# A change to a kernel

A Trainium2 kernel in raw Bass. Each change is traced through the code before it is run; then its result is given, and at the end why.

## The inputs

The reference program's inputs, by name, type and shape:

~~~text
x: float32 [16, 128, 160, 160]
L0_conv_proj_w: float32 [64, 128]
L0_conv_dw1_w3: float32 [64, 1, 3, 3]
L0_conv_dw1_b3: float32 [64]
L0_conv_dw1_w5: float32 [64, 1, 5, 5]
L0_conv_dw1_b5: float32 [64]
L0_conv_dw2_w7: float32 [64, 1, 7, 7]
L0_conv_dw2_b7: float32 [64]
L0_conv_dw2_w9: float32 [64, 1, 9, 9]
L0_conv_dw2_b9: float32 [64]
L0_conv_dw2_w11: float32 [64, 1, 11, 11]
L0_conv_dw2_b11: float32 [64]
L0_conv_att1_w: float32 [2, 64]
L0_conv_att1_b: float32 [2]
L0_conv_att2_w: float32 [3, 64]
L0_conv_att2_b: float32 [3]
L0_conv_sp_w: float32 [2, 2, 7, 7]
L0_conv_sp_b: float32 [2]
~~~

## The kernel

This version passes the check below. Parts that the changes do not touch are left out, as marked.

~~~python
from contextlib import ExitStack
import concourse.bass as bass
from concourse import mybir
ALU = mybir.AluOpType
ACT = mybir.ActivationFunctionType
AX = mybir.AxisListType
F32 = mybir.dt.float32
I32 = mybir.dt.int32
H = W = 160
PIX = H * W
C, C2 = 128, 64
K1 = (3, 5)
K2 = (7, 9, 11)
Q1 = 4
RIN1, ROUT1 = 32, 28
NB1 = 6
T1 = W // Q1
TO1 = T1 + 1
N1 = NB1 * TO1
J1 = 11
WB1 = 8 * RIN1
G = 4
NG = C2 // G
WH = W // 2
FW = 16
NF = WH // FW
NFS = NB1 * NF
XCR = 3
MAPS_AFTER = 5
RR, CC = 6, 10
PB = RR * CC
BR, BK = 9, 6
NPHS = (5, 4)
SL = 270
SLO = 243
TY, TJ = 23, 20
WS2 = 360
SHIFTS = ((0, 0), (-1, 0), (1, 0), (0, 1), (-1, 1), (1, 1))
NT = 27
NU2 = 5
ROWS2 = 18
NU1 = 16
PX1 = 80
SPB = 40
W1B = 5
MEAN_STEPS, ROUTE_STEPS = 17, 30
AFTER = {0: (("f1", 0),), 1: (("gt", 0), ("f1", 1)), 2: (("f2", 0), ("f1", 2)), 3: (("f2", 1), ("f1", 3)),
         4: (("f2", 2), ("f1", 4)), 5: (("f2", 3), ("f1", 5)), 6: (("f2", 4), ("f1", 6)),
         7: (("f1", 7),), 8: (("f1", 8),), 9: (("f1", 9),), 10: (("f1", 10),),
         11: (("f1", 11),), 12: (("f1", 12), ("f1", 13)), 13: (("f1", 14),), 14: (("f1", 15),), 15: ()}
AFTER_LAST = {0: (("gt", 0), ("f1", 0), ("f2", 0)), 1: (("f1", 1), ("f1", 2), ("f2", 1)), 2: (("f1", 3), ("f1", 4), ("f2", 2)),
              3: (("f1", 5), ("f1", 6), ("f2", 3)), 4: (("f1", 7), ("f1", 8), ("f2", 4))}
AFTER_LAST.update({g: (("f1", g + 4),) for g in range(5, 12)})
AFTER_LAST.update({g: () for g in range(12, 16)})
def conv_block(nc, x, proj_w, w1, b1, w2, b2, att1_w, att1_b, att2_w, att2_b, sp_w, sp_b, out):
    B = x.shape[0]
    ctx = ExitStack()
    with ctx:
        def sb(name, shape, dt=F32):
            return ctx.enter_context(nc.sbuf_tensor(name, shape, dt))
        def sem(name):
            return ctx.enter_context(nc.semaphore(name))
        def dram(name, shape, dt=F32):
            return nc.dram_tensor(name, shape, dt).ap()
        pad1_d = dram("pad1_d", (2 * C2 * J1, 64))
        padsp_d = dram("padsp_d", (28, 128))
        band1_d = dram("band1_d", (RIN1, 2, C2, J1 * 32))
        bandsp_d = dram("bandsp_d", (48, 28, 64))
        tab2_d = dram("tab2_d", (3, C2, TJ, TY * CC))
        w2_d = dram("w2_d", (3, 64, C2, WS2))
        bias_d = dram("bias_d", (2, C2))
        nat_d = dram("nat_d", (B, H, W, C2))
        strip_d = dram("strip_d", (3, BK, 54, 30 * C2))
        map1_d = dram("map1_d", (B, 2, 168, W))
        map2_d = dram("map2_d", (B, 2, 168, W))
        gate_d = dram("gate_d", (B, 168, W))
        X = sb("X", [128, NB1, TO1, C2])
        L = sb("L", [128, SL * C2])
        RX = sb("RX", [128, 15680])
        RA, RE, RO, RS = RX[:, 0:5120], RX[:, 5120:10240], RX[:, 10240:15360], RX[:, 15360:15680]
        xsb = [t.rearrange("p (i w) -> p i w", w=W) for t in (RE, RO)]
        w2t = [RA[:, 720 * j:720 * j + 720].rearrange("p (c z) -> p c z", c=2) for j in range(4)]
        binf = [RA[:, 2880 + 1080 * q:2880 + 1080 * q + 1080] for q in range(2)]
        xc = [RA[:, 512 * q:512 * q + 512] for q in range(XCR)]
        Mt = RA[0:NT, 1536:3696].rearrange("p (m z) -> p m z", m=2)
        nat1 = RA[:, 1536:2496]
        m1 = RA[:, 3696:4336].rearrange("p (b w) -> p b w", b=4)
        Xf = X[:, :, :, :].rearrange("p b t c -> p (b t c)")
        at = [[t[0:PX1, 1280 * q:1280 * q + 1280].rearrange("p (r j c) -> p r j c", r=2, j=10) for q in range(2)] for t in (RA, Xf)]
        pr = [[t[0:PX1, 2560 + 1280 * q:2560 + 1280 * q + 1280] for q in range(2)] for t in (RA, Xf)]
        xf = [RE[:, 0:ROWS2 * W], RO[:, 0:ROWS2 * W]]
        MM = sb("MM", [128, 1464])
        w1t = [t.rearrange("p (c z) -> p c z", c=2) for t in [RE[:, 2880 + 704 * j:2880 + 704 * j + 704] for j in range(3)]
               + [MM[:, 704 * j:704 * j + 704] for j in range(2)]]
        xa = [[t[:, 800 * q:800 * q + 800] for q in range(3)] for t in (RX[:, 13120:15520], Xf[:, 5120:7520])]
        sg = RO[64:64 + SPB, 0:1280].rearrange("p (o n) -> p o n", o=2)
        Gt = RO[0:NT, 0:1080]
        Gp = RO[0:NT, 1080:2232].rearrange("p (f z) -> p f z", f=9)
        Lc = L[:, :].rearrange("p (n c) -> p n c", c=C2)
        ident = sb("ident", [128, 128])
        wsp = sb("wsp", [128, 7, 128])
        minc = sb("minc", [128, 4, W + 6])
        M1 = MM[:, 0:492].rearrange("p (m z) -> p m z", m=2)
        M2 = MM[:, 492:978].rearrange("p (m z) -> p m z", m=2)
        M2a = MM[:, 978:1464].rearrange("p (m z) -> p m z", m=2)
        mask = sb("mask", [32, 18])
        G1 = sb("G1", [PX1, NU1, 2, 10])
        G2s = sb("G2s", [128, SL])
        wn1 = sb("wn1", [C2, 34])
        projt = sb("projt", [C, C2])
        a1t = sb("a1t", [C2, 2])
        a2t = sb("a2t", [C2, 3])
        b1n = sb("b1n", [C2, 2])
        b2n = sb("b2n", [C2, 3])
        attb = sb("attb", [1, 5])
        spbt = sb("spbt", [128, 2])
        bias1 = sb("bias1", [128, C2])
        part = sb("part", [128, NB1, 6])
        stats = sb("stats", [128, 5, 5])
        psx = sb("psx", [C2, 5, 5])
        srow = sb("srow", [C2, 5, 5])
        swin = sb("swin", [C2, 5, 5])
        wmul = sb("wmul", [C2, 25 + 9])
        pooled = sb("pooled", [C2, 3])
        lg = sb("lg", [1, 32])
        idx = sb("idx", [1, 4], I32)
        tab2 = L[0:C2, 0:3 * TJ * TY * CC].rearrange("p (v j y u) -> p v j y u", v=3, j=TJ, y=TY)
# ... lines 128 to 133 left out
        psA = [ctx.enter_context(nc.psum_tensor(f"psA{i}", [128, 512], F32)) for i in range(2)]
        psB = [ctx.enter_context(nc.psum_tensor(f"psB{i}", [128, 512], F32)) for i in range(2)]
        psC = [ctx.enter_context(nc.psum_tensor(f"psC{i}", [128, 512], F32)) for i in range(4)]
# ... lines 137 to 200 left out
        g2_ready = sem("g2_ready")
        att2_gated = sem("att2_gated")
        f2_mm = sem("f2_mm")
        f2_add = sem("f2_add")
        xf_loaded = [sem(f"xf_loaded{i}") for i in range(2)]
        out2_stored = [sem(f"out2_stored{i}") for i in range(2)]
        at_loaded = [sem(f"at_loaded{i}") for i in range(2)]
# ... lines 208 to 213 left out
        XA = (6, 5, 5)
        NZ = 12
        ST1, SST, LND, MP2 = 16 * 24, 16 * 18, 16 * 24, 16 * 12
        def wait(eng, s, value):
            if isinstance(value, int) and value <= 0:
                return
            eng.wait_ge(s, value)
        def wait_alone(eng, s, value):
            if isinstance(value, int) and value <= 0:
                return
            eng.wait_ge(s, value)
            eng.sem_inc(waits_met)
        def repeat(eng, lo, hi, body, written=0):
            for i in range(lo, min(lo + written, hi)):
                body(i)
            if lo + written < hi:
                with eng.Fori(lo + written, hi) as i:
                    body(i)
        class Turn:
            def __init__(self, s):
# ... lines 234 to 240 left out
                self.also = fixed and s == B
                self.after = AFTER_LAST if fixed and s == B + 1 else AFTER
                self.conv2 = not fixed or 1 <= s <= B
                self.next = not fixed or s + 1 < B
                self.first = 1 if fixed and s <= 1 else 0
        def samples(eng, body):
            for s in range(4):
                body(Turn(s))
            with eng.Fori(4, B - 1) as s:
                body(Turn(s))
            for s in range(B - 1, B + 2):
                body(Turn(s))
        def neg_step(ap, count):
            return bass.AP(ap.tensor, ap.offset, [list(ap.ap[0]), [-1, count]])
        def view(ap, offset, dims):
            return bass.AP(ap.tensor, ap.offset + offset, [list(ap.ap[0])] + [list(d) for d in dims])
        def wait_x(eng, s, b):
            eng.wait_ge(x_loaded[b % 2], 16 * (3 * s + b // 2 + 1))
        def w1_count(s, pair):
            return 16 * ((7 if pair % W1B < 2 else 6) * s + pair // W1B + 1)
        def late(n):
            return 1 if isinstance(n, int) and n >= B - 3 else 0
        def xa_count(n, u):
            return 32 * (XA[u % 3] * n + u // 3 + 1)
        def xf_count(m, u):
            return X2[u % 2] * m + (32 * (u // 2 + 1) if u < 4 else 80)
        def row_groups(r):
            return ((0, 48), (48, 6 if r == 0 else 5))
        block = ctx.enter_context(nc.Block())
        @block.sync
        def _(sp):
            with nc.allow_non_contiguous_dma(reason="small weights, once"):
                o = 0
                for n, w in enumerate((*w1, *w2)):
                    kk = w.shape[2] * w.shape[3]
                    src = w.rearrange("c a h w -> c (a h w)")
# ... lines 277 to 291 left out
                for v in range(2):
                    sp.dma_start(bias_d[v:v + 1, :], bass.AP(b1[v].tensor, 0, [[C2, 1], [1, C2]])).then_inc(s_wnat, 16)
            def expand(band, pad, rows, n, width, done):
                sp.dma_start(bass.AP(band.tensor, 0, [[width, n], [n * width, rows], [1, width]]),
                             bass.AP(pad.tensor, width - 1, [[2 * width, n], [-1, rows], [1, width]])).then_inc(done, 16)
            sp.wait_ge(pad1_stored, 16)
            expand(band1_d, pad1_d, RIN1, 2 * C2 * J1, 32, s_band1)
# ... lines 299 to 330 left out
            def load_maps(m):
                wait_alone(sp, map2_stored, MP2 * (m + 1))
                wait_alone(sp, sp_mm, 2 * m)
                for k in range(2):
                    sp.dma_start(minc[64 * k:64 * k + 48, :, 3:3 + W],
                                 bass.AP(map2_d.tensor, m * (2 * 168 * W) + k * 168 * W, [[W, 48], [SPB * W, 4], [1, W]])
                                 ).then_inc(min_loaded, 16)
            def load_xf(m, u):
                for par in range(2 if u < 4 else 1):
                    n = min(ROWS2, H - 36 * u - 18 * par)
                    sp.dma_start(xf[u % 2][64 * par:64 * par + 64, 0:n * W],
                                 x[m, C2:C, 36 * u + 18 * par:36 * u + 18 * par + n, :].rearrange("c h w -> c (h w)")
                                 ).then_inc(xf_loaded[u % 2], 16)
            def store_xf(m, u):
                sp.wait_ge(f2_add, 45 * m + 9 * (u + 1))
                for par in range(2 if u < 4 else 1):
                    n = min(ROWS2, H - 36 * u - 18 * par)
                    sp.dma_start(out[m, C2:C, 36 * u + 18 * par:36 * u + 18 * par + n, :].rearrange("c h w -> c (h w)"),
                                 xf[u % 2][64 * par:64 * par + 64, 0:n * W]).then_inc(out2_stored[u % 2], 16)
            def load_gate(m):
                wait_alone(sp, gate_sum, m + 1)
                sp.dma_start(gate_d[m, 0:H, :].rearrange("(b i) w -> i b w", i=SPB),
                             sg[:, 0, :].rearrange("p (b w) -> p b w", w=W)).then_inc(gate_stored, 16)
                wait_alone(sp, gate_stored, 16 * (m + 1))
                for cg in range(2):
                    for k in range(3):
                        n = 10 if (cg, k) == (1, 2) else 30
                        src = bass.AP(gate_d.tensor, m * (168 * W) + 90 * cg + 30 * k, [[18 * W, BR], [W, 18], [1, n]])
                        dst = Gt[k:NT:3, 540 * cg:540 * cg + 540].rearrange("p (r j) -> p r j", j=30)[:, :, 0:n]
                        sp.dma_start(dst, src).then_inc(g2_loaded, 16)
            def land(s, bc):
                for p, po, r, lo, hi in ((0, 0, 0, 0, 192), (1, 0, 0, 192, 320), (1, 128, 1, 0, 64), (2, 0, 1, 64, 256)):
                    src = bass.AP(strip_d.tensor, (p * BK + bc) * 54 * 1920 + po, [[192, PB], [6 * 1920, BR], [1, hi - lo]])
                    sp.dma_start(Lc[64 * r:64 * r + PB].rearrange("p (n f) c -> p n (f c)", f=5)[:, BR * bc:BR * bc + BR, lo:hi],
                                 src).then_inc(landed, 16)
            def store_att1(s):
                wait_alone(sp, conv1_evac, 32 * (s + 1))
                for b in range(NB1):
                    n = min(ROUT1, H - ROUT1 * b)
                    for k in range(Q1):
                        t0, j = (1 if k < 2 else 0), (k + 2) % 4
                        dst = bass.AP(nat_d.tensor, s * (PIX * C2) + (ROUT1 * b * W + j) * C2, [[W * C2, n], [Q1 * C2, T1], [1, C2]])
                        sp.dma_start(dst, X[32 * k:32 * k + n, b, t0:t0 + T1, :]).then_inc(att1_stored, 16)
# ... lines 374 to 387 left out
            def load_g1(m):
                wait_alone(sp, pr_ready, 16 * m)
                sp.dma_start(G1[:, :, :, :].rearrange("p u r j -> p (u r) j"),
                             bass.AP(gate_d.tensor, m * (168 * W), [[10, PX1], [800, 32], [1, 10]])).then_inc(g1_loaded, 16)
            def turn(t):
                s, m = t.s, t.m
                if t.two:
# ... lines 395 to 402 left out
                    if t.conv2:
                        wait_alone(sp, strip_stored, SST * s)
                    for u in range(NU2):
                        store_xf(m, u)
                        if t.conv2:
                            land(s - 1, u)
                        if u < 3:
                            wait_alone(sp, out2_stored[u % 2], xf_count(m, u))
                            load_xf(m, u + 2)
                    if t.conv2:
# ... lines 413 to 430 left out
        def _(pool):
# ... lines 432 to 448 left out
            def load_x(s, b):
# ... lines 450 to 457 left out
                else:
                    wait_alone(pool, x_summed, jb - 1)
                    wait_alone(pool, proj_mm, NF * (jb - 1))
                lo, hi = max(0, ROUT1 * b - 2), min(H, ROUT1 * b + 30)
                i0 = lo - (ROUT1 * b - 2)
                pool.dma_start(xsb[b % 2][:, i0:i0 + hi - lo, :], x[s, :, lo:hi, :]).then_inc(x_loaded[b % 2], 16)
            def zero_rows(s, b):
                jb = s * NB1 + b
                if b == 0:
                    wait_alone(pool, conv1_mm, 32 * s)
                    wait_alone(pool, out2_stored[0], X2[0] * (s - 2))
                else:
                    wait_alone(pool, x_summed, jb - 1)
                    wait_alone(pool, proj_mm, NF * (jb - 1))
                rows = slice(0, 2) if b == 0 else slice(H - (ROUT1 * b - 2), RIN1)
                nc.gpsimd.memset(xsb[b % 2][:, rows, :], 0.0).then_inc(x_zeroed, 1)
                wait_alone(pool, x_zeroed, 2 * s + (1 if b == 0 else 2))
            load_x(0, 0)
            load_x(0, 1)
            def zero(dst, parts, times, n):
                pool.dma_start(dst, view(minc[0:parts, :, :], 0, [[0, times], [1, n]])).then_inc(s_zeroed, 16)
# ... lines 479 to 490 left out
            def set_ones():
                pool.wait_ge(tab2_stored, 16)
                nc.gpsimd.memset(L[:, :], 1.0).then_inc(s_ones, 1)
                pool.wait_ge(s_ones, 1)
            def double_w2(k, h, j):
                wait_alone(pool, w2_loaded[j], 16 * (k * 8 + h + 1))
                nc.gpsimd.tensor_copy(w2t[j][64:128, :, :], w2t[j][0:64, :, :]).then_inc(w2_doubled, 1)
            def store_map1(s):
                wait_alone(pool, nat1_ready, s + 1)
                for m in range(2):
                    v = nat1[64 + 32 * m:64 + 32 * m + 28, :].rearrange("p (b w) -> p b w", w=W)
                    d = map1_d[s, m, 3:3 + 140, :].rearrange("(b i) w -> i b w", i=ROUT1)
                    pool.dma_start(d, v[:, 0:5, :]).then_inc(map1_stored, 16)
                    pool.dma_start(map1_d[s, m, 143:163, :], v[0:20, 5, :]).then_inc(map1_stored, 16)
            def load_at(n, u):
                pool.dma_start(at[late(n)][u % 2].rearrange("p r j c -> p r (j c)"),
                               bass.AP(nat_d.tensor, n * (PIX * C2) + u * (10 * W * C2), [[10 * C2, PX1], [5 * W * C2, 2], [1, 640]])
                               ).then_inc(at_loaded[u % 2], 16)
            def load_xa(n, u):
                for k in range(2):
                    src = bass.AP(x.tensor, n * (C * PIX) + u * (10 * W) + 5 * W * k, [[PIX, C2], [1, 800]])
                    pool.dma_start(xa[late(n)][u % 3][64 * k:64 * k + 64, :], src).then_inc(xa_loaded[u % 3], 16)
            def store_xa(n, u):
                wait_alone(pool, f1_add, 32 * n + 2 * u + 2)
                for k in range(2):
                    dst = bass.AP(out.tensor, n * (C * PIX) + u * (10 * W) + 5 * W * k, [[PIX, C2], [1, 800]])
                    pool.dma_start(dst, xa[late(n)][u % 3][64 * k:64 * k + 64, :]).then_inc(out1_stored[u % 3], 16)
# ... lines 518 to 533 left out
            def piece1(n, u):
                if u < NU1 - 2:
                    wait_alone(pool, pr_ready, 16 * n + u + 1)
                    load_at(n, u + 2)
                    wait_alone(pool, out1_stored[(u + 2) % 3], xa_count(n, u + 2) - 32)
                    load_xa(n, u + 2)
                store_xa(n, u)
            def turn(t):
# ... lines 542 to 549 left out
                if t.one:
                    begin1(t, n)
                    for u in range(NU1):
                        piece1(n, u)
                if t.also:
# ... lines 555 to 563 left out
                if t.also:
                    for g in range(NG):
                        piece1(n + 1, g)
                        if g < NG - 2:
                            for p in range(2):
                                double_w2(k, (g + 2) // 2, 2 * (g % 2) + p)
                elif t.conv2:
                    def pairs(h):
                        for j in range(4):
                            double_w2(k, h, j)
# ... lines 574 to 584 left out
        def _(act):
# ... lines 586 to 594 left out
            def drain(s, f, n):
                act.wait_ge(proj_mm, n + 1)
                wait(act, turn_mm, n - XCR + 1)
                nc.scalar.activation(xc[f % XCR], psA[f % 2][:, :], ACT.Identity).then_inc(xc_ready, 1)
            def evac_proj(s, f, n):
                b, k = divmod(f, NF)
                act.wait_ge(turn_mm, n + 1)
                dst = X[:, b, 0:T1, :].rearrange("p (v t) c -> p t v c", v=2)[:, 4 * k:4 * k + 4, :, :]
                nc.scalar.activation(dst, psB[f % 2][:, :].rearrange("p (t v c) -> p t v c", t=4, v=2),
                                     ACT.Identity).then_inc(proj_evac, 1)
            def project(s):
                n0 = NFS * s
                if isinstance(s, int) and s == 0:
                    act.wait_ge(pads_stored, 16 * 5)
                drain(s, 0, n0)
                wait_alone(act, red1_steps, s)
                wait_alone(act, att1_stored, ST1 * s)
                for f in range(1, NFS):
                    drain(s, f, n0 + f)
                    evac_proj(s, f - 1, n0 + f - 1)
                evac_proj(s, NFS - 1, n0 + NFS - 1)
            def load_w1(pair, v1):
                act.dma_start(w1t[pair % W1B][0:32, :, :].rearrange("p c z -> p (c z)"),
                              band1_d[:, v1, 2 * pair:2 * pair + 2, :].rearrange("p c z -> p (c z)")).then_inc(w1_loaded[pair % W1B], 16)
            def widen_w1(s, pair):
                t = w1t[pair % W1B]
                wait_alone(act, w1_loaded[pair % W1B], w1_count(s, pair))
                nc.scalar.activation(t[32:64, :, 32:352], t[0:32, :, 0:320], ACT.Identity).then_inc(w1_steps, 1)
            def double_w1(s, pair):
                t = w1t[pair % W1B]
                wait_alone(act, w1_steps, 32 * s + pair + 1)
                nc.scalar.activation(t[64:128, :, 96:352], t[0:64, :, 32:288], ACT.Identity).then_inc(w1_ready, 1)
            def evac_conv1(s, pair):
                for ch in range(2):
                    c = 2 * pair + ch
                    ins = nc.scalar.activation(X[:, :, :, c:c + 1].rearrange("p b t c -> p (b t c)"),
                                               psA[pair % 2][:, ch * N1:(ch + 1) * N1], ACT.Identity, bias=bias1[:, c:c + 1])
                ins.then_inc(conv1_evac, 1)
            def sigmoids(m):
                wait_alone(act, out2_stored[1], X2[1] * m)
                wait_alone(act, x_summed, NB1 * min(m + 3, B) if isinstance(m, int) else NB1 * (m + 3))
                for hf in range(2):
                    act.wait_ge(sp_mm, 2 * m + hf + 1)
                    for o in range(2):
                        ins = nc.scalar.activation(sg[:, o, 320 * hf:320 * hf + 320], psB[hf][64 * o:64 * o + SPB, 0:320],
                                                   ACT.Sigmoid, bias=spbt[64 * o:64 * o + SPB, o:o + 1])
                    ins.then_inc(sig_done, 1)
            def load_w2(pair, j, v2):
                act.dma_start(w2t[j][0:64, :, :].rearrange("p c z -> p (c z)"),
                              w2_d[v2, :, bass.ds(2 * pair, 2), :].rearrange("p c z -> p (c z)")).then_inc(w2_loaded[j], 16)
            def bring(g, q):
                nc.scalar.activation(binf[q].rearrange("p (c f n) -> p c f n", c=G, f=5),
                                     Lc[:, :, bass.ds(g * G, G)].rearrange("p (n f) c -> p c f n", f=5),
                                     ACT.Identity).then_inc(bin_ready, 1)
            def evac_conv2(g, p):
                for r in range(2):
                    nq = 3 * NPHS[r]
                    src = psC[2 * p + r][0:124, 0:18 * nq].rearrange("p (c q b) -> p b q c", c=2, b=BR)
                    dst = Lc[0:124, :, bass.ds(g * G + 2 * p, 2)].rearrange("p (u q t) c -> p u q t c", q=NT, t=2)
                    for par in range(2):
                        ins = nc.scalar.activation(dst[:, 0:NU2 - par, 15 * r:15 * r + nq, par, :], src[:, par:BR:2, :, :], ACT.Identity)
                ins.then_inc(conv2_evac, 1)
            def turn(t):
# ... lines 658 to 662 left out
                if t.new:
# ... lines 664 to 676 left out
                    wait_alone(act, bias_loaded, 16 * (s + 1))
                for g in range(NG):
                    if t.new:
                        for pair in (2 * g, 2 * g + 1):
# ... lines 681 to 686 left out
                            if pair + 2 < 32:
                                double_w1(s, pair + 2)
                    if g == NG - 2 and t.conv2:
                        wait_alone(act, map1_stored, 64 * s)
                        if t.two:
# ... lines 692 to 704 left out
                    def groups(h, more=True):
                        for q in range(2):
                            if more or q == 0:
                                bring(2 * h + q + 1, 1 - q)
                            for p in range(2):
                                pair = 4 * h + 2 * q + p
                                wait_alone(act, conv2_mm, k * 32 + pair + 1)
                                if more:
                                    load_w2(pair + 4, 2 * q + p, v2)
                                evac_conv2(2 * h + q, p)
# ... lines 715 to 718 left out
        def _(pe):
# ... lines 720 to 732 left out
            def turn_x(s, b, k):
                f = b * NF + k
                n = s * NFS + f
                pe.wait_ge(xc_ready, n + 1)
                wait(pe, proj_evac, n - 1)
                for i in range(4):
                    ins = nc.tensor.transpose(psB[(b + k) % 2][:, 128 * i:128 * i + 128], xc[f % XCR][:, 128 * i:128 * i + 128], ident[:, :])
                ins.then_inc(turn_mm, 1)
            def turn_map2(m):
                wait_alone(pe, red2_steps, 2 * (m + 1))
                for mm in range(2):
                    for p in range(3):
                        e = 3 * mm + p
                        wait_alone(pe, map2_evac, 6 * m + e - 3)
                        for f in range(3):
                            o = NT * (3 * p + f)
                            ins = nc.tensor.transpose(psC[e % 4][0:NT, 124 * f:124 * f + 124], M2[0:124, mm, o:o + NT], ident[0:124, 0:124])
                        ins.then_inc(map2_mm, 1)
            def project_all(t):
                s = t.s
                if isinstance(s, int) and s == 0:
                    pe.wait_ge(ident_ready, 1)
                wait_alone(pe, conv1_evac, 32 * s)
                fills = [(b, k) for b in range(NB1) for k in range(NF)]
                project(s, *fills[0])
                wait_alone(pe, f2_add, 45 * t.m)
                wait_alone(pe, f1_add, 32 * t.n)
                for f, ((b, k), (bn, kn)) in enumerate(zip(fills[:-1], fills[1:])):
                    project(s, bn, kn)
                    turn_x(s, b, k)
                    if f == MAPS_AFTER and t.two:
                        turn_map2(t.m)
                turn_x(s, *fills[-1])
            def route(t):
                s = t.s
                pe.wait_ge(stats_ready, s + 1)
                wait_alone(pe, xc_ready, NFS * (s + 1))
                nc.tensor.matmul(psA[0][0:C2, 0:25], projt[:, :], stats[:, :, :].rearrange("p r c -> p (r c)"),
                                 start=True, stop=True).then_inc(stats_mm, 1)
                if t.two:
                    wait_alone(pe, proj_evac, NFS * (s + 1))
                    spatial(t.m, 0)
                wait_alone(pe, pool_ready, s + 1)
                for n, (o, m, rhs) in enumerate(((32, 2, a1t), (40, 3, a2t), (48, 3, a2t))):
                    ins = nc.tensor.matmul(psA[0][0:1, o:o + m], pooled[:, n:n + 1], rhs[:, :], start=True, stop=True)
                ins.then_inc(logits_mm, 1)
                if t.two:
                    spatial(t.m, 1)
            def conv1(s, pair):
                wait_alone(pe, w1_ready, 32 * s + pair + 1)
                wait_alone(pe, conv1_evac, s * 32 + pair - 1)
                w = w1t[pair % W1B]
                for ch in range(2):
                    c = 2 * pair + ch
                    o = psA[pair % 2][:, ch * N1:(ch + 1) * N1].rearrange("p (b t) -> p b t", t=TO1)
                    rhs = X[:, :, 0:T1, c:c + 1].rearrange("p b t c -> p b (t c)")
                    nc.tensor.matmul(o[:, :, 0:T1], w[:, ch, 96:224], rhs, start=True, stop=False, skip_group_check=True)
                    ins = nc.tensor.matmul(o[:, :, 1:1 + T1], w[:, ch, 224:352], rhs, start=False, stop=True,
                                           skip_group_check=True)
                ins.then_inc(conv1_mm, 1)
            def spatial(m, hf):
                if isinstance(m, int) and m == 0:
                    pe.wait_ge(s_wsp, 32)
                wait_alone(pe, min_steps, 3 * (m + 1))
                for kw in range(7):
                    ins = nc.tensor.matmul(psB[hf][0:104, 0:320], wsp[0:112, kw, 0:104], minc[0:112, 2 * hf:2 * hf + 2, kw:kw + W],
                                           start=(kw == 0), stop=(kw == 6))
                ins.then_inc(sp_mm, 1)
            def turn_gate(m):
                wait_alone(pe, sig_done, 2 * (m + 1))
                wait_alone(pe, g2_spread, m + 1)
                for f in range(9):
                    ins = nc.tensor.transpose(psB[0][0:124, NT * f:NT * f + NT], Gp[:, f, 0:124], ident[0:NT, 0:NT])
                ins.then_inc(g2_mm, 1)
            def finish2(m, u):
                wait_alone(pe, att2_gated, NU2 * m + u + 1)
                for t9 in range(9):
                    t = 9 * u + t9
                    p, k = divmod(t9, 3)
                    if t >= 2:
                        wait_alone(pe, f2_add, 45 * m + t - 1)
                    for f in range(3):
                        q = 9 * p + 3 * f + k
                        slot = 2 * NT * u + 2 * q
                        ins = nc.tensor.transpose(psB[t % 2][:, 124 * f:124 * f + 124], L[0:124, slot * C2:slot * C2 + 128],
                                                  ident[0:124, 0:124])
                    ins.then_inc(f2_mm, 1)
            def finish1(n, u):
                pe.wait_ge(pr_ready, 16 * n + u + 1)
                for hb in range(2):
                    wait(pe, f1_add, 2 * (16 * n + u) + hb - 1)
                    for jj in range(5):
                        j = 5 * hb + jj
                        ins = nc.tensor.transpose(psB[hb][:, PX1 * jj:PX1 * jj + PX1], pr[late(n)][u % 2][:, 128 * j:128 * j + 128],
                                                  ident[0:PX1, 0:PX1])
                    ins.then_inc(f1_mm, 1)
            def conv2(k, g, q, h):
                wait_alone(pe, bin_ready, 16 * k + g + 1)
                src = binf[q].rearrange("p (c f k b) -> p c f k b", c=G, f=5, k=BK)
                for p in range(2):
                    wait_alone(pe, w2_doubled, 32 * k + 4 * h + 2 * q + p + 1)
                    wait_alone(pe, conv2_evac, k * 32 + 2 * g + p - 1)
                    for ch in range(2):
                        for n, (dr, dc) in enumerate(SHIFTS):
                            a, b = max(0, -dr), min(BR, BR - dr)
                            z = 180 * dc + 60 * (1 - dr)
                            for r in range(2):
                                nf = NPHS[r]
                                for cg in range(2):
                                    kk = 3 - (dc if cg == 1 else 0)
                                    o = psC[2 * p + r][64 * cg:64 * cg + PB, ch * nf * 27:(ch + 1) * nf * 27].rearrange(
                                        "p (f k b) -> p f k b", f=nf, k=3)
                                    rows = slice(64 * r, 64 * r + PB + 1)
                                    ins = nc.tensor.matmul(o[:, :, 0:kk, a:b], w2t[2 * q + p][rows, ch, z:z + PB],
                                                           src[rows, 2 * p + ch, 0:nf, 3 * cg + dc:3 * cg + dc + kk, a + dr:b + dr],
                                                           start=(n == 0), stop=(n == 5), skip_group_check=True)
                    ins.then_inc(conv2_mm, 1)
            def turn(t):
                s, m, n, k = t.s, t.m, t.n, t.k
                if t.new:
                    project_all(t)
                    route(t)
                    pe.wait_ge(idx_ready, s + 1)
                    wait_alone(pe, proj_evac, NFS * (s + 1))
                else:
                    wait_alone(pe, f2_add, 45 * m)
                    wait_alone(pe, f1_add, 32 * n)
                    if t.two:
                        wait_alone(pe, sig_done, 2 * m)
                        turn_map2(m)
                        for hf in range(2):
                            spatial(m, hf)
                pieces, halves = 0, 0
                for g in range(NG):
                    if t.new:
                        for pair in (2 * g, 2 * g + 1):
                            conv1(s, pair)
                    for what, u in t.after[g]:
                        if what == "f1" and t.one:
                            if t.two:
                                wait_alone(pe, f2_add, 45 * m + 9 * halves)
                                if halves == 0 and pieces > 0:
                                    wait_alone(pe, g2_ready, m + 1)
                                if pieces == 0:
                                    wait_alone(pe, sig_done, 2 * (m + 1))
                            finish1(n, u)
                            pieces += 1
                        if what != "f1" and t.two:
                            if t.one and pieces > 0:
                                wait_alone(pe, f1_add, 32 * n + 2 * pieces)
                            if what == "gt":
                                turn_gate(m)
                            else:
                                finish2(m, u)
                                halves += 1
                if t.conv2:
                    if isinstance(s, int) and s == 1:
                        pe.wait_ge(psum_set, 1)
                    wait_alone(pe, map2_evac, 6 * (s - 1))
                    def groups(h):
                        for q in range(2):
                            conv2(k, 2 * h + q, q, h)
                    if t.also:
                        wait_alone(pe, f2_add, 45 * (m + 1))
                        for g in range(NG):
                            conv2(k, g, g % 2, g // 2)
                            finish1(n + 1, g)
                    else:
                        repeat(pe, 0, 8, groups, t.first)
            samples(pe, turn)
        @block.vector
        def _(dve):
            for t in psC:
                ins = nc.vector.memset(t[:, :], 1.0)
            ins.then_inc(psum_set, 1)
            dve.wait_ge(s_memset, 1)
            dve.wait_ge(s_wnat, 16 * 21)
            o = 0
            for v, k in enumerate(K1):
                e = (5 - k) // 2
                for kh in range(k):
                    src = wnat[:, o + kh * k + k - 1:o + kh * k + k]
                    ins = nc.vector.tensor_copy(pad1[:, v, 7 - e - (k - 1):7 - e + 1, 31 - e - kh], neg_step(src, k))
                o += k * k
            ins.then_inc(s_pad, 1)
            for kh in range(7):
                for i in range(2):
                    ins = nc.vector.tensor_copy(
                        padsp[:, 14 * i:14 * i + 14, 63 - kh].rearrange("p (k o) -> p o k", o=2),
                        spw[:, :].rearrange("p (o i h w) -> p o i h w", o=2, i=2, h=7)[:, :, i, kh, :])
            ins.then_inc(s_pad, 1)
            for v in range(3):
                ins = nc.vector.tensor_copy(btile[:, v, 60:120], b2n[:, v:v + 1].broadcast_to([C2, PB]))
            ins.then_inc(s_pad, 1)
            for v, k in enumerate(K2):
                e = (11 - k) // 2
                for a in range(k):
                    src = wnat[:, o + a * k + k - 1:o + a * k + k]
                    ins = nc.vector.tensor_copy(pad2[:, v, 16 - e - a, 19 - e - (k - 1):19 - e + 1], neg_step(src, k))
                o += k * k
            ins.then_inc(pad2_done, 1)
            dve.wait_ge(pad2_done, 1)
            for v in range(3):
                src = view(pad2[:, v, :, :].rearrange("p y z -> p (y z)"), 19, [[-1, TJ], [29, TY], [1, CC]])
                ins = nc.vector.tensor_copy(tab2[:, v, :, :, :], src)
            ins.then_inc(s_pad, 1)
            def take_x(s, b):
                q = b % 2
                wait_x(dve, s, b)
                own = slice(2, 2 + (ROUT1 if b < NB1 - 1 else H - ROUT1 * (NB1 - 1)))
                xs = xsb[q]
                if b == 0 or b == NB1 - 1:
                    dve.wait_ge(x_zeroed, 2 * s + (1 if b == 0 else 2))
                    r0, i0 = (1, 2) if b == 0 else (3, 20)
# ... lines 947 to 952 left out
            def stats_total(s):
                dve.wait_ge(x_summed, NB1 * (s + 1))
                nc.vector.tensor_reduce(stats[:, 0, 1:5], part[:, :, 2:6].rearrange("p b k -> p k b"), AX.X, ALU.add)
                nc.vector.tensor_reduce(stats[:, 0, 0:1], part[:, :, 0], AX.X, ALU.add).then_inc(stats_ready, 1)
            def stepper(s, n):
                def step(ins):
                    n[0] += 1
                    ins.then_inc(route_steps, 1)
                    dve.wait_ge(route_steps, s * ROUTE_STEPS + n[0])
                return step
# ... lines 963 to 968 left out
                    def line(t, k):
                        return t[:, k, :] if ax == 0 else t[:, :, k]
# ... lines 971 to 1010 left out
            def reduce1(s):
                dve.wait_ge(conv1_evac, 32 * (s + 1))
                src = X[:, :, :, :].rearrange("p b t c -> p (b t) c")
                nc.vector.tensor_reduce(M1[:, 0, :], src, AX.X, ALU.add)
                nc.vector.tensor_reduce(M1[:, 1, :], src, AX.X, ALU.max).then_inc(red1_steps, 1)
            def spread1(s):
                dve.wait_ge(red1_steps, s + 1)
                wait_alone(dve, map1_stored, 64 * s)
                for m in range(2):
                    a = M1[:, m, :].rearrange("p (b t) -> p b t", t=TO1)
                    d = nat1[64 + 32 * m:64 + 32 * m + ROUT1, :].rearrange("p (b t k) -> p b t k", b=NB1, k=Q1)
                    for k in range(Q1):
                        t0 = 1 if k < 2 else 0
                        ins = nc.vector.tensor_copy(d[:, :, :, (k + 2) % 4], a[32 * k:32 * k + ROUT1, :, t0:t0 + T1])
                ins.then_inc(nat1_ready, 1)
            def reduce2(k, parts=((24, 0, 48, M2a), (32, 48, 64, M2))):
                for part2, lo, hi, dst in parts:
                    dve.wait_ge(conv2_evac, 32 * k + part2)
                    src = Lc[0:124, :, lo:hi].rearrange("p (u f k t) c -> p f u k t c", u=NU2, k=3, t=2)
                    for mm, op in ((0, ALU.add), (1, ALU.max)):
                        for par in range(2):
                            nc.vector.tensor_reduce(dst[0:124, mm, :].rearrange("p (f b k) -> p f b k", f=9, k=3)[:, :, par:BR:2, :],
                                                    src[:, :, 0:NU2 - par, :, par, :], AX.X, op).then_inc(red2_parts, 1)
                if parts[-1][0] < 32:
                    return
                dve.wait_ge(red2_parts, 8 * (k + 1))
                for mm, op in ((0, ALU.add), (1, ALU.max)):
                    nc.vector.tensor_tensor(M2[0:124, mm, :], M2[0:124, mm, :], M2a[0:124, mm, :], op).then_inc(red2_steps, 1)
            def spread2(m):
                for e in range(6):
                    mm, p = divmod(e, 3)
                    dve.wait_ge(map2_mm, 6 * m + e + 1)
                    if e == 0:
                        wait_alone(dve, map2_stored, MP2 * m)
                    for cg in range(2):
                        src = view(psC[e % 4][0:NT, :], 64 * cg, [[124, 3], [CC, RR], [1, CC]])
                        d = view(Mt[:, mm, :], 540 * cg + 30 * p, [[1, 3], [90, RR], [3, CC]])
                        mk = view(mask[0:NT, :], p, [[0, 3], [3, RR], [0, CC]])
                        ins = nc.vector.tensor_tensor(d, src, mk, ALU.mult)
                    ins.then_inc(map2_evac, 1)
            def combine(m):
                dve.wait_ge(min_loaded, 64 * (m + 1))
                px = slice(3, 3 + W)
                nc.vector.tensor_tensor(minc[64:112, :, px], m1[64:112, :, :], minc[64:112, :, px], ALU.max).then_inc(min_steps, 1)
                nc.vector.tensor_tensor(minc[0:48, :, px], m1[0:48, :, :], minc[0:48, :, px], ALU.add).then_inc(min_steps, 1)
                dve.wait_ge(min_steps, 3 * m + 2)
                nc.vector.tensor_scalar(minc[0:48, :, px], minc[0:48, :, px], 1.0 / C, None, ALU.mult).then_inc(min_steps, 1)
            def sum_gate(m):
                dve.wait_ge(sig_done, 2 * (m + 1))
                nc.vector.tensor_tensor(sg[:, 0, :], sg[:, 0, :], sg[:, 1, :], ALU.add).then_inc(gate_sum, 1)
            def spread_gate(m):
                dve.wait_ge(g2_loaded, 96 * (m + 1))
                for f in range(3):
                    for p in range(3):
                        s2 = Gt[:, :].rearrange("p (g r t c f) -> p t f g r c", g=2, t=3, c=CC, f=3)[:, p, f]
                        d = Gp[:, 3 * p + f, :].rearrange("p (g z) -> p g z", g=2)[:, :, 0:PB].rearrange("p g (r c) -> p g r c", c=CC)
                        ins = nc.vector.tensor_copy(d, s2)
                ins.then_inc(g2_spread, 1)
            def take_gate(m):
                dve.wait_ge(g2_mm, m + 1)
                for cg in range(2):
                    rows = slice(64 * cg, 64 * cg + PB)
                    for par in range(2):
                        dst = G2s[rows, :].rearrange("p (u f k t) -> p f u k t", u=NU2, k=3, t=2)[:, :, 0:NU2 - par, :, par]
                        src = psB[0][rows, 0:9 * NT].rearrange("p (f b k) -> p f b k", f=9, k=3)[:, :, par:BR:2, :]
                        ins = nc.vector.tensor_copy(dst, src)
                ins.then_inc(g2_ready, 1)
                dve.wait_ge(g2_ready, m + 1)
            def gate2(m, u):
                n = 2 * NT
                t = Lc[0:124, n * u:n * u + n, :]
                nc.vector.tensor_tensor(t, t, G2s[0:124, n * u:n * u + n].unsqueeze(2).broadcast_to([124, n, C2]),
                                        ALU.mult).then_inc(att2_gated, 1)
            def finish2(m, u):
                q = u % 2
                rows = slice(0, 128 if u < 4 else 64)
                dve.wait_ge(xf_loaded[q], xf_count(m, u))
                for t9 in range(9):
                    t = 9 * u + t9
                    p, k = divmod(t9, 3)
                    dve.wait_ge(f2_mm, 45 * m + t + 1)
                    pv = psB[t % 2][rows, 0:372].rearrange("p (f z) -> p f z", f=3)
                    def add(g0, ng, c0, n, f):
                        o = p * W + 90 * g0 + 30 * k + 3 * c0
                        dims = ([[90, ng]] if ng > 1 else []) + [[3 * W, RR], [3, n], [1, f]]
                        sdims = ([[64, ng]] if ng > 1 else []) + [[CC, RR], [1, n], [124, f]]
                        d = view(xf[q][rows, :], o, dims)
                        return nc.vector.tensor_tensor(d, view(psB[t % 2][rows, :], 64 * g0 + c0, sdims), d, ALU.add)
                    if k < 2:
                        ins = add(0, 2, 0, CC, 3)
                    else:
                        add(0, 1, 0, CC, 3)
                        add(1, 1, 0, 3, 3)
                        ins = add(1, 1, 3, 1, 1)
                    ins.then_inc(f2_add, 1)
            def gate1(n, u):
                q = u % 2
                dve.wait_ge(at_loaded[q], 16 * (8 * n + u // 2 + 1))
                wait(dve, f1_mm, 2 * (16 * n + u) - 2)
                g = G1[:, u:u + 1, :, :].rearrange("p u r j -> p (u j) r").unsqueeze(3).broadcast_to([PX1, 10, 2, C2])
                nc.vector.tensor_tensor(pr[late(n)][q].rearrange("p (j r c) -> p j r c", j=10, r=2), at[late(n)][q].rearrange("p r j c -> p j r c"), g,
                                        ALU.mult).then_inc(pr_ready, 1)
            def finish1(n, u):
                q = u % 2
                dve.wait_ge(xa_loaded[u % 3], xa_count(n, u))
                for hb in range(2):
                    dve.wait_ge(f1_mm, 2 * (16 * n + u) + hb + 1)
                    src = psB[hb][:, 0:5 * PX1].rearrange("p (j r g) -> p r g j", j=5, r=5)
                    d = xa[late(n)][u % 3].rearrange("p (r g j) -> p r g j", r=5, j=10)[:, :, :, 5 * hb:5 * hb + 5]
                    nc.vector.tensor_tensor(d, src, d, ALU.add).then_inc(f1_add, 1)
            def turn(t):
                s, m, n, k = t.s, t.m, t.n, t.k
                if t.two:
                    spread2(m)
                if t.new:
                    for b in range(2, NB1 - 1):
                        take_x(s, b)
                if t.two:
                    combine(m)
                if t.new:
                    take_x(s, NB1 - 1)
                    stats_total(s)
                    route_means(s)
                    route_indices(s)
                if t.two:
                    sum_gate(m)
                if t.one and (t.new or t.conv2):
                    wait_alone(dve, g1_loaded, 16 * (n + 1))
                    for u in range(2):
                        gate1(n, u)
                for g in range(NG):
                    for what, u in t.after[g]:
                        if what == "f1" and t.one:
                            finish1(n, u)
                            if u < NU1 - 2:
                                gate1(n, u + 2)
                        if what != "f1" and t.two:
                            if what == "gt":
                                spread_gate(m)
                                take_gate(m)
                                gate2(m, 0)
                                if not t.new and not t.conv2:
                                    wait_alone(dve, g1_loaded, 16 * (n + 1))
                                    for v in range(2):
                                        gate1(n, v)
                                gate2(m, 1)
                            else:
                                finish2(m, u)
                                if u < NU2 - 2:
                                    gate2(m, u + 2)
                if t.new:
                    reduce1(s)
                if t.next:
                    take_x(s + 1, 0)
                    take_x(s + 1, 1)
                if t.also:
                    wait_alone(dve, g1_loaded, 16 * (n + 2))
                    for u in range(2):
                        gate1(n + 1, u)
                    for u in range(NU1):
                        finish1(n + 1, u)
                        if u < NU1 - 2:
                            gate1(n + 1, u + 2)
                        if u == 13:
                            reduce2(k, ((24, 0, 48, M2a),))
                    reduce2(k, ((32, 48, 64, M2),))
                elif t.conv2:
                    reduce2(k)
                if t.new:
                    if isinstance(s, int) and s == 0:
                        dve.wait_ge(s_zeroed, 16 * NZ)
                    spread1(s)
            for b in range(2):
                take_x(0, b)
            samples(dve, turn)
_INS = ['x', 'L0_conv_proj_w', 'L0_conv_dw1_w3', 'L0_conv_dw1_b3', 'L0_conv_dw1_w5', 'L0_conv_dw1_b5',
        'L0_conv_dw2_w7', 'L0_conv_dw2_b7', 'L0_conv_dw2_w9', 'L0_conv_dw2_b9', 'L0_conv_dw2_w11', 'L0_conv_dw2_b11',
        'L0_conv_att1_w', 'L0_conv_att1_b', 'L0_conv_att2_w', 'L0_conv_att2_b', 'L0_conv_sp_w', 'L0_conv_sp_b']
def kernel(**inputs):
    import numpy as _np
    import concourse.bacc as _bacc
    from concourse import mybir as _mybir
    from concourse.bass_utils import run_bass_kernel_spmd as _run
    nc = _bacc.Bacc("TRN2", target_bir_lowering=False, num_devices=1)
    arrays, a = {}, {}
    for name in _INS:
        v = _np.ascontiguousarray(inputs[name])
        arrays[f"in_{name}_dram"] = v
        a[name.replace("L0_conv_", "")] = nc.dram_tensor(f"in_{name}_dram", v.shape, _mybir.dt.from_np(v.dtype),
                                                         kind="ExternalInput").ap()
    x = a["x"]
    out = nc.dram_tensor("out_0_dram", tuple(inputs["x"].shape), F32, kind="ExternalOutput").ap()
    conv_block(nc, x, a["proj_w"], [a["dw1_w3"], a["dw1_w5"]], [a["dw1_b3"], a["dw1_b5"]],
               [a["dw2_w7"], a["dw2_w9"], a["dw2_w11"]], [a["dw2_b7"], a["dw2_b9"], a["dw2_b11"]],
               a["att1_w"], a["att1_b"], a["att2_w"], a["att2_b"], a["sp_w"], a["sp_b"], out)
    r = _run(nc, [arrays], core_ids=[0])
    return r.results[0]["out_0_dram"]
~~~

## The check

Each version is built for the chip and then run in the instruction-level simulator with its race detector on. The run must end, and the outputs must be finite and agree with the reference within bounds. A version can fail by a data race, a semaphore race, a deadlock, NaN or inf, wrong values, a read of memory that it has not written, or a refusal by the build. The simulator fills memory that was never written with NaN and refuses most reads of bytes that still belong to an earlier tile.

## Change 1, to the kernel above

~~~diff
--- before.py
+++ after.py
@@ -44,14 +44,19 @@
 SPB = 40
 W1B = 5
 MEAN_STEPS, ROUTE_STEPS = 17, 30
-AFTER = {0: (("f1", 0),), 1: (("gt", 0), ("f1", 1)), 2: (("f2", 0), ("f1", 2)), 3: (("f2", 1), ("f1", 3)),
-         4: (("f2", 2), ("f1", 4)), 5: (("f2", 3), ("f1", 5)), 6: (("f2", 4), ("f1", 6)),
-         7: (("f1", 7),), 8: (("f1", 8),), 9: (("f1", 9),), 10: (("f1", 10),),
-         11: (("f1", 11),), 12: (("f1", 12), ("f1", 13)), 13: (("f1", 14),), 14: (("f1", 15),), 15: ()}
-AFTER_LAST = {0: (("gt", 0), ("f1", 0), ("f2", 0)), 1: (("f1", 1), ("f1", 2), ("f2", 1)), 2: (("f1", 3), ("f1", 4), ("f2", 2)),
-              3: (("f1", 5), ("f1", 6), ("f2", 3)), 4: (("f1", 7), ("f1", 8), ("f2", 4))}
-AFTER_LAST.update({g: (("f1", g + 4),) for g in range(5, 12)})
-AFTER_LAST.update({g: () for g in range(12, 16)})
+STEPS2 = 9 * NU2
+AFTER = {pair: [] for pair in range(C2 // 2)}
+for _u, _pair in enumerate((0, 3, 5, 7, 9, 11, 13, 15, 17, 19, 21, 23, 25, 27, 29, 30)):
+    AFTER[_pair].append(("f1", _u))
+AFTER[3].append(("gt", 0))
+for _c in range((STEPS2 + 1) // 2):
+    AFTER[4 + _c - (_c + 1) // 5].append(("f2", _c))
+AFTER_LAST = {pair: [] for pair in range(C2 // 2)}
+AFTER_LAST[0] = [("gt", 0), ("f1", 0)]
+for _c in range((STEPS2 + 1) // 2):
+    AFTER_LAST[1 + _c].append(("f2", _c))
+for _u in range(1, NU1):
+    AFTER_LAST[2 * _u].append(("f1", _u))
 def conv_block(nc, x, proj_w, w1, b1, w2, b2, att1_w, att1_b, att2_w, att2_b, sp_w, sp_b, out):
     B = x.shape[0]
     ctx = ExitStack()
@@ -804,11 +809,12 @@
                 for f in range(9):
                     ins = nc.tensor.transpose(psB[0][0:124, NT * f:NT * f + NT], Gp[:, f, 0:124], ident[0:NT, 0:NT])
                 ins.then_inc(g2_mm, 1)
-            def finish2(m, u):
-                wait_alone(pe, att2_gated, NU2 * m + u + 1)
-                for t9 in range(9):
-                    t = 9 * u + t9
+            def finish2(m, c):
+                for t in range(2 * c, min(2 * c + 2, STEPS2)):
+                    u, t9 = divmod(t, 9)
                     p, k = divmod(t9, 3)
+                    if t9 == 0:
+                        wait_alone(pe, att2_gated, NU2 * m + u + 1)
                     if t >= 2:
                         wait_alone(pe, f2_add, 45 * m + t - 1)
                     for f in range(3):
@@ -863,14 +869,13 @@
                         for hf in range(2):
                             spatial(m, hf)
                 pieces, halves = 0, 0
-                for g in range(NG):
+                for pair in range(C2 // 2):
                     if t.new:
-                        for pair in (2 * g, 2 * g + 1):
-                            conv1(s, pair)
-                    for what, u in t.after[g]:
+                        conv1(s, pair)
+                    for what, u in t.after[pair]:
                         if what == "f1" and t.one:
                             if t.two:
-                                wait_alone(pe, f2_add, 45 * m + 9 * halves)
+                                wait_alone(pe, f2_add, 45 * m + min(2 * halves, STEPS2))
                                 if halves == 0 and pieces > 0:
                                     wait_alone(pe, g2_ready, m + 1)
                                 if pieces == 0:
@@ -1081,13 +1086,14 @@
                 t = Lc[0:124, n * u:n * u + n, :]
                 nc.vector.tensor_tensor(t, t, G2s[0:124, n * u:n * u + n].unsqueeze(2).broadcast_to([124, n, C2]),
                                         ALU.mult).then_inc(att2_gated, 1)
-            def finish2(m, u):
-                q = u % 2
-                rows = slice(0, 128 if u < 4 else 64)
-                dve.wait_ge(xf_loaded[q], xf_count(m, u))
-                for t9 in range(9):
-                    t = 9 * u + t9
+            def finish2(m, c):
+                for t in range(2 * c, min(2 * c + 2, STEPS2)):
+                    u, t9 = divmod(t, 9)
+                    q = u % 2
+                    rows = slice(0, 128 if u < 4 else 64)
                     p, k = divmod(t9, 3)
+                    if t9 == 0:
+                        dve.wait_ge(xf_loaded[q], xf_count(m, u))
                     dve.wait_ge(f2_mm, 45 * m + t + 1)
                     pv = psB[t % 2][rows, 0:372].rearrange("p (f z) -> p f z", f=3)
                     def add(g0, ng, c0, n, f):
@@ -1103,6 +1109,8 @@
                         add(1, 1, 0, 3, 3)
                         ins = add(1, 1, 3, 1, 1)
                     ins.then_inc(f2_add, 1)
+                    if t9 == 8 and u < NU2 - 2:
+                        gate2(m, u + 2)
             def gate1(n, u):
                 q = u % 2
                 dve.wait_ge(at_loaded[q], 16 * (8 * n + u // 2 + 1))
@@ -1138,8 +1146,8 @@
                     wait_alone(dve, g1_loaded, 16 * (n + 1))
                     for u in range(2):
                         gate1(n, u)
-                for g in range(NG):
-                    for what, u in t.after[g]:
+                for pair in range(C2 // 2):
+                    for what, u in t.after[pair]:
                         if what == "f1" and t.one:
                             finish1(n, u)
                             if u < NU1 - 2:
@@ -1156,8 +1164,6 @@
                                 gate2(m, 1)
                             else:
                                 finish2(m, u)
-                                if u < NU2 - 2:
-                                    gate2(m, u + 2)
                 if t.new:
                     reduce1(s)
                 if t.next:
~~~

### Trace

1. Hunks in order.
- Tables: adds `STEPS2 = 45`. `AFTER` and `AFTER_LAST` get keys 0..31 (pairs) instead of 0..15, and "f2" entries become 23 chunks of two steps.
- PE `finish2(m, c)`: two steps per call, `att2_gated` wait only at `t9 == 0`; writes `psB[t % 2]`, waits `f2_add`.
- PE `turn`: loop over 32 pairs; the `f2_add` wait before "f1" becomes `45 * m + min(2 * halves, STEPS2)`.
- DVE `finish2(m, c)`: same chunking, `xf_loaded` wait at `t9 == 0`.
- DVE: `gate2(m, u + 2)` moves inside `finish2` at `t9 == 8`; writes `Lc`, increments `att2_gated`.
- DVE `turn`: loop over 32 pairs; the old `gate2` call is removed.

2. The `AFTER` table by hand. Pair = `4 + _c - (_c + 1) // 5`: c0..3 go to 4..7, c4 to 7, c5..8 to 8..11, c9 to 11, c14 to 15, c19 to 19, c22 to 22. Range is (45+1)//2 = 23 chunks; c22 covers `range(44, 45)`, one step. Total 45 `f2_mm` and 45 `f2_add`, matching the constant 45. The "f1" list has 16 pairs, u = 0..15, giving 32 `f1_mm`. Order: pair 0 f1(0); pair 3 f1(1), gt; pair 4 c0; pair 5 f1(2), c1; pair 7 f1(3), c3, c4. `gate2` is called for 0, 1 after gt and 2, 3, 4 at t = 8, 17, 26: five, equal to `NU2`. Counts hold.

3. Pair 3 now has f1(1) before gt; the old group 1 had gt before f1(1). Does `psB[0]` stay ordered? PE f1(0): pieces 0, waits `sig_done >= 2*(m+1)`. PE f1(1): `halves == 0 and pieces > 0`, so `wait_alone(pe, g2_ready, m + 1)`. `t.two` is true here whenever m is a valid sample, and "f1" needs `t.one`.

4. Who increments `g2_ready`? Only DVE `take_gate(m)`: `ins.then_inc(g2_ready, 1)`. Before this turn it has run for samples 0..m-1, so the value is m. `take_gate(m)` begins with `dve.wait_ge(g2_mm, m + 1)`. `g2_mm` is incremented only in PE `turn_gate(m)`: `ins.then_inc(g2_mm, 1)`, value m before this turn. In `AFTER[3]` the list is `[("f1", 1), ("gt", 0)]`, since the f1 loop appends before `AFTER[3].append(("gt", 0))`. So PE's `turn_gate(m)` stands after the `g2_ready` wait in PE's own stream. PE waits for `g2_ready = m+1`, which needs `g2_mm = m+1`, which needs a PE instruction behind that wait. For m = 0 the target is 1, so the `value <= 0` early return in `wait_alone` does not skip it.

5. The DVE side does not even reach `take_gate`. Its pair-3 list runs `finish1(n, 1)` first, which waits `f1_mm >= 2*(16n+1) + 1`; PE has produced only 32n+2 after f1(0), and f1(1) is behind the stuck wait. Both engines stop, on every schedule. In the old table gt came first in group 1, so `turn_gate` preceded the wait and the cycle did not exist.

6. Which turn meets it? It needs `t.one` and `t.two` true with `self.after = AFTER`. The definitions of `one`, `two`, `m` and `n` in `__init__` are left out. The printed lines show the combination is intended: `self.after = AFTER_LAST if fixed and s == B + 1 else AFTER`, so all turns but the last use `AFTER`, including those inside `eng.Fori(4, B - 1)`, and the nested `if what == "f1" and t.one: if t.two:` guards the shared `psB` there. The first turn with both flags set reaches step 4.

7. Is there an earlier fault, in a turn with `t.two` only? Such a turn runs gt at pair 3, then c0 at pair 4. PE `turn_gate` waits `sig_done` and `g2_spread`, writes `psB[0]`. c0, t = 0 writes `psB[0]` after `att2_gated >= 5m+1`; `gate2(m, 0)` follows `take_gate`, which ends in `dve.wait_ge(g2_ready, m + 1)`, so the read of `psB[0]` has completed. t = 1 writes `psB[1]`, last read by the sigmoids, covered by `sig_done`. t = 2 waits `f2_add >= 45m+1`, the reader of t = 0. Middle: t = 9 (c4) waits `att2_gated >= 5m+2`, given after gt. t = 18 waits 5m+3, given after DVE t = 8. t = 44 waits `f2_add >= 45m+43`. Each bank write follows its previous reader's increment.

8. In such a turn, the DVE waits: t = 0 `xf_loaded[0]` at `xf_count(m, 0)`, t = 18 needs `load_xf(m, 2)`, which SP issues after `store_xf(m, 0)` (`f2_add >= 45m+9`) and `out2_stored`. Same order and values as the full nine-step form; only `conv1` pairs are interleaved on PE, and they use `psA` and their own semaphores. The ACT waits in lines 681 to 686 are left out. In turns with neither flag the flat 32-pair loop emits the same `conv1` sequence as before. A turn with `t.one` only takes no `g2_ready` wait, and `finish1` keeps its own `f1_add` wait.

9. Chunk boundaries against "f1", had step 4 been passed. f1(2) at pair 5 has halves = 1 and waits `f2_add >= 45m+2`: both banks drained. c1 after it waits `f1_add >= 32n + 2*3`. After c22, halves = 23 and `min(46, 45)` = 45 is reachable. These close on the printed waits.

10. `AFTER_LAST`: pair 0 gt, f1(0); c at pairs 1..23; f1(u) at 2u, appended after the chunk. f1(0) has pieces 0, so no `g2_ready` wait; PE f1(0) waits `pr_ready`, set by `gate1` issued after `take_gate` in the `not t.new and not t.conv2` branch, as in the old last turn. f1(1) at pair 2 has halves 2, so the `g2_ready` line is skipped. No cycle in this table.

11. The moved `gate2(m, u + 2)` sits after the add of t9 = 8, the same DVE position as before in sequence; it touches `Lc` slots of u+2, which PE reads only after `att2_gated`. No new operand, no space growth, nothing for the build to refuse.

12. Weighing. The only fault found is the cycle of steps 3 to 5: PE waits on `g2_ready` ahead of its own `turn_gate`, and DVE waits on `f1_mm` from the blocked f1(1). It is certain in the first turn with both `t.one` and `t.two` under `AFTER`, and no race was found in earlier turns. The forecast is a deadlock.

Verdict before the run: it deadlocks (chance of passing: 2 in 100).

### Result

The version deadlocked.

~~~text
DeadlockException: Deadlock detected!
simulate(): machine quiescent with 7 timeline(s) still parked — deadlock:
  Core 0: PE waits for DVE, DVE waits for PE.
  The program has branches, so an instruction said to be still to come may never run.
  Core 0: PE is stuck at I-12258 (EventSemaphore, just before kernel.py:832): g2_ready (Sem172) is 1 and must be >= 2. DVE I-20389 (TensorCopy, kernel.py:1081) would add 1, but comes 16 instructions after I-20369, where DVE is stuck; 4 more instructions would add to it.
  Core 0: DVE is stuck at I-20369 (TensorTensor, kernel.py:1128): f1_mm (Sem186) is 2 and must be >= 3. PE I-12265 (Matmult, kernel.py:832) would add 1, but comes 6 instructions after I-12258, where PE is stuck; 189 more instructions would add to it.
  Core 0: SP is stuck at I-422 (EventSemaphore, just before kernel.py:346): g2_mm (Sem171) is 1 and must be >= 2. PE I-12286 (Matmult, kernel.py:810) would add 1, but comes 23 instructions after I-12258, where PE is stuck; 4 more instructions would add to it.
  Core 0: ACT is stuck at I-6218 (EventSemaphore, just before kernel.py:622): conv1_mm (Sem141) is 100 and must be >= 101. PE I-12294 (Matmult, kernel.py:795) would add 1, but comes 29 instructions after I-12258, where PE is stuck; 91 more instructions would add to it.
  Core 0: PL is stuck at I-1634 (EventSemaphore, just before kernel.py:522): f1_add (Sem187) is 2 and must be >= 4. DVE I-20369 (TensorTensor, kernel.py:1128) would add 1, but DVE is stuck at it; 189 more instructions would add to it.
~~~

## Trying a fix

Steps 3 to 5 found it: PE's `g2_ready` wait (1, needs 2; `m` = 1) precedes `turn_gate`, while DVE's `f1_mm` wait (2, needs 3; `n` = 0) precedes `take_gate`. `AFTER[3].append(("gt", 0))` set this order; `gt` must come first there.

~~~diff
--- before.py
+++ after.py
@@ -49,5 +49,5 @@
 for _u, _pair in enumerate((0, 3, 5, 7, 9, 11, 13, 15, 17, 19, 21, 23, 25, 27, 29, 30)):
     AFTER[_pair].append(("f1", _u))
-AFTER[3].append(("gt", 0))
+AFTER[3].insert(0, ("gt", 0))
 for _c in range((STEPS2 + 1) // 2):
     AFTER[4 + _c - (_c + 1) // 5].append(("f2", _c))
~~~

PE now reaches `turn_gate` after f1(0), and DVE reaches `take_gate` before `finish1(n, 1)`, so `g2_ready` can advance. Both engines read the same table, and no count or buffer changes. The remaining risk is a fault first exposed where f1 pieces and two-step chunks interleave, or an ordering against left-out SP, Pool or ACT lines. The printed `f2_add` and `f1_add` waits cover each alternation on `psB`, so a pass is likely. Chance of passing: 88 in 100.

The patched version passed the check.

The pass confirms that the turns with f1, gt and f2 finish within the bounds and without a reported race; it was not run on a chip. The patch cures the fault, adds no wait and keeps the 32-pair tables. "The printed `f2_add` and `f1_add` waits cover each alternation on `psB`" is too wide: from gt to f1(1) the cover is `g2_ready`. In `AFTER_LAST[0]` gt already comes first.

## Why change 1 failed

The rule comes from the code: a wait must not precede, in its own engine's stream, the instruction that its increment depends on. The same wait stands in the original kernel, where `("gt", 0)` came before `("f1", 1)`. The wait itself is needed, since it protects `psB[0]` until `take_gate` has read it. The cycle holds on every schedule and a chip would hang as well (not run); the Trainium skill page "Debugging Trainium Hangs" names unsatisfiable semaphore waits as a cause of hangs.

The trace in hindsight. Steps 3 to 5 decided it, and they hold. Step 6 rested on the left-out definitions of `one`, `two`, `m` and `n`; the first result settles the turn as s = 3 (`conv1_mm` is 100 = 32·3 + 4), m = 1, n = 0; sample 0's gt had already run, in a turn without f1. Step 8 leaves the left-out ACT waits open.

To carry over. When a change reorders work on several engines, write out each engine's final order and follow each wait back, through the other engines, to the increments that it needs. Where these depend on an instruction of the waiting engine itself, that instruction must come before the wait.
